# A change to a kernel

A Trainium2 kernel in raw Bass. Each change is traced through the code before it is run; then its result is given, and at the end why.

## The inputs

From the reference program:

~~~python
kernel_name = 'mk_prb_d2_jaxref_r4_2d12f4'
~~~

The reference program's inputs, by name, type and shape:

~~~text
L0_attn_x: float32 [1, 2048, 512]
L0_attn_Wqkv: float32 [512, 1536]
L0_attn_bqkv: float32 [1536]
L0_attn_Wo: float32 [512, 512]
L0_attn_bo: float32 [512]
L0_ffn_Wg: float32 [2, 512]
L0_ffn_W0a: float32 [1024, 512]
L0_ffn_b0a: float32 [1024]
L0_ffn_W0b: float32 [512, 1024]
L0_ffn_b0b: float32 [512]
L0_ffn_W1a: float32 [1024, 512]
L0_ffn_b1a: float32 [1024]
L0_ffn_W1b: float32 [512, 1024]
L0_ffn_b1b: float32 [512]
L1_attn_log_decay: float32 [16]
L1_attn_Wq: float32 [512, 512]
L1_attn_Wk: float32 [512, 512]
L1_attn_Wv: float32 [512, 512]
L1_attn_Wo: float32 [512, 512]
L1_attn_Wg1: float32 [512, 32]
L1_attn_Wg2: float32 [32, 512]
L1_attn_norm_w: float32 [512]
L1_ffn_w1: float32 [1408, 512]
L1_ffn_w2: float32 [1408, 512]
L1_ffn_w3: float32 [512, 1408]
~~~

## The kernel

This version passes the check below. Parts that the changes do not touch are left out, as marked.

~~~python
from contextlib import ExitStack
import numpy as np
import concourse.bass as bass
from concourse import mybir
F32 = mybir.dt.float32
F32R = mybir.dt.float32r
BF16 = mybir.dt.bfloat16
U32, I32 = mybir.dt.uint32, mybir.dt.int32
ALU = mybir.AluOpType
ACT = mybir.ActivationFunctionType
AX = mybir.AxisListType
P = 128
T = 2048
D = 512
KT = D // P
CH = 512
NCH = T // CH
NH = 16
HD = D // NH
HPG = P // HD
TT = CH // P
QT = T // P
NT = QT + 1
FH = 1024
FT = FH // P
GH = 1408
GT = GH // P
LN_EPS = 1e-5
NEG = -1e30
class Stage:
    def __init__(self, nc, name):
        self.nc, self.name, self.stack, self.sems = nc, name, ExitStack(), []
    def __enter__(self):
        return self
    def __exit__(self, *a):
        self.stack.__exit__(*a)
        self.nc.clear_and_free_semaphores(self.sems)
        self.nc.all_engine_barrier()
    def sb(self, name, shape, dt=F32):
        return self.stack.enter_context(self.nc.sbuf_tensor(f"{self.name}_{name}", shape, dt))
    def ps(self, name, shape):
        return self.stack.enter_context(self.nc.psum_tensor(f"{self.name}_{name}", shape, F32))
    def sem(self, name):
        self.sems.append(self.nc.alloc_semaphore(f"{self.name}_{name}"))
        return self.sems[-1]
    def block(self):
        return self.stack.enter_context(self.nc.Block())
class Chain:
    def __init__(self, eng, sem, base):
        self.eng, self.sem, self.base, self.n = eng, sem, base, 0
    def link(self, ins):
# ... lines 52 to 59 left out
        for par in range(2):
# ... lines 61 to 69 left out
class WeightSplit:
    def __init__(self, st, width, pieces, depth=4, stage=None):
        if stage is None:
            stage = [st.sb(f"wstage{i}", [P, width])[:] for i in range(depth)]
        self.pieces, self.stage, self.depth = pieces, stage, len(stage)
        self.loaded = [st.sem(f"w_loaded{i}") for i in range(self.depth)]
        self.hi_done = st.sem("w_hi_done")
        self.lo_done = st.sem("w_lo_done")
# ... lines 78 to 102 left out
class Quantizer:
    WIDTH = GH // 2
    PIECES = D * GH // P // WIDTH
    def __init__(self, st, weights):
        self.weights = weights
        self.raw = [st.sb(f"q_raw{i}", [P, self.WIDTH]) for i in range(2)]
        self.below, self.above = st.sb("q_below", [P, self.WIDTH]), st.sb("q_above", [P, self.WIDTH])
        self.out = st.sb("q_out", [P, self.WIDTH], F32R)
        self.total, self.thr = st.sb("q_total", [P, P]), st.sb("q_thr", [P, 2])
        self.loaded = [st.sem(f"q_loaded{i}") for i in range(2)]
        self.summed, self.moved, self.thr_set = st.sem("q_summed"), st.sem("q_moved"), st.sem("q_thr_set")
        self.cut, self.made, self.stored = st.sem("q_cut"), st.sem("q_made"), st.sem("q_stored")
    def run(self, pool):
        pieces = [0, 0]
        adds = [0]
        def step(ins):
            ins.then_inc(self.summed, 1)
            adds[0] += 1
            pool.wait_ge(self.summed, adds[0])
# ... lines 122 to 135 left out
        for j, (w_d, q_d, sums_d) in enumerate(self.weights):
# ... lines 137 to 163 left out
            for k in range(self.PIECES):
                n = j * self.PIECES + k
                pool.wait_ge(self.loaded[k % 2], pieces[k % 2] * 16)
                if n:
                    pool.wait_ge(self.made, n)
# ... lines 169 to 175 left out
                pool.tensor_tensor(self.out[:], self.above[:], self.below[:], ALU.subtract).then_inc(self.made, 1)
                pool.wait_ge(self.made, n + 1)
# ... lines 178 to 190 left out
    chain.link(dve.scalar_tensor_tensor(out=tmp, in0=var, scalar=eps, in1=tmp, op0=ALU.add, op1=ALU.mult))
    chain.link(dve.tensor_scalar(tmp, tmp, -0.5, 1.5, ALU.mult, ALU.add))
    chain.link(dve.tensor_tensor(out, out, tmp, ALU.mult))
class TokenNorm:
    LINKS = 5
    def __init__(self, st, x, xh, xl, ident, turned_out, eps, raw=None):
        self.raw = x if raw is None else raw
        self.x, self.xh, self.xl, self.ident, self.out, self.eps = x, xh, xl, ident, turned_out, eps
        self.halves = st.sb("ln_halves", [P, TT, 6])
        self.mv = [st.sb(f"ln_mv{i}", [P, TT, 2]) for i in range(2)]
        self.root, self.inv, self.tmp = (st.sb(n, [P, TT]) for n in ("ln_root", "ln_inv", "ln_tmp"))
        self.halved, self.counted = st.sem("ln_halved"), st.sem("ln_counted")
        self.root_ready, self.newton = st.sem("ln_root_ready"), st.sem("ln_newton")
        self.normed, self.turned = st.sem("ln_normed"), st.sem("ln_turned")
        self.xh_ready, self.xl_ready = st.sem("ln_xh_ready"), st.sem("ln_xl_ready")
# ... lines 206 to 229 left out
    def turn(self, pe, c):
        if c:
            pe.wait_ge(self.xl_ready, c * KT)
        for t in range(TT):
            pe.wait_ge(self.normed, c * TT + t + 1)
            for k in range(KT):
                ins = pe.transpose(self.out[:, k, t * P:(t + 1) * P], self.x[c % 2][:, t, k * P:(k + 1) * P], self.ident)
# ... lines 237 to 240 left out
        act.activation(self.xh[c % 2][:, k, :], self.out[:, k, :], ACT.Copy).then_inc(self.xh_ready, 1)
    def low(self, dve, c, k):
        dve.wait_ge(self.xh_ready, c * KT + k + 1)
        dve.tensor_tensor(self.xl[c % 2][:, k, :], self.out[:, k, :], self.xh[c % 2][:, k, :].bitcast(F32),
                          ALU.subtract).then_inc(self.xl_ready, 1)
class Early:
    def __init__(self, st):
        self.wah, self.wbh = st.sb("wah", [P, 2, KT * FH], F32R), st.sb("wbh", [P, 2, KT * FH], F32R)
        self.cst = st.sb("cst", [P, 3, P])
        self.ident, self.neg_q, self.neg_k = (st.sb(n, [P, P], BF16) for n in ("ident", "neg_q", "neg_k"))
    @staticmethod
    def operands(t):
        return t[0:KROWS, 1, :].rearrange("p (h t) -> p h t", h=2)
def load_queries(eng, q, p, t, qh_d, ql_d, aq_d, arrived):
    rows = slice(p * 2 * HD, (p + 1) * 2 * HD)
    for b, q_d in enumerate((qh_d, ql_d, qh_d)):
        eng.dma_start(q[b * HD:(b + 1) * HD, :, t].bitcast(F32),
                      q_d[rows, t].rearrange("(h f) t -> f h t", h=2)).then_inc(arrived, 16)
    eng.dma_start(q[QROWS:SROWS, :, t].bitcast(F32),
                  aq_d[p * 8:p * 8 + 8, t].rearrange("(h r) t -> r h t", h=2)).then_inc(arrived, 16)
def load_keys(eng, k, p, t, kh_d, kl_d, ak_d, arrived):
    rows = slice(p * 2 * HD, (p + 1) * 2 * HD)
    for b, k_d in enumerate((kh_d, kh_d, kl_d)):
        eng.dma_start(k[b * HD:(b + 1) * HD, :, t].bitcast(F32),
                      k_d[rows, t].rearrange("(h f) t -> f h t", h=2)).then_inc(arrived, 16)
# ... lines 266 to 268 left out
def normed_qkv_stage(nc, early, w_d, bqk_d, bv_d, x_d, cst_d, wg_d, diff, xn_d, qh_d, ql_d, kh_d, kl_d, v_d, alibi):
    NQK, NP = 2 * KT, 2 * KT + TT
    STATS_AT, ROOT_AT, NORM_AT, GATES_AT, TURN_AT, HIGH_AT, LOW_AT = 0, 1, 2, 4, 5, 6, 7
    with Stage(nc, "qkv") as st:
# ... lines 273 to 276 left out
        ident, eps = early.cst[:, 0, :], st.sb("eps", [P, 1])
# ... lines 278 to 280 left out
        wg, product = st.sb("wg", [P, 2, D]), st.sb("product", [P, D])
# ... lines 282 to 292 left out
        made, taken = st.sem("made"), st.sem("taken")
# ... lines 294 to 299 left out
        block = st.block()
        @block.sync
        def _(sp):
# ... lines 303 to 310 left out
            sp.dma_start(early.cst[:], cst_d).then_inc(ident_in, 16)
# ... lines 312 to 339 left out
        def _(pe):
            pe.wait_ge(ident_in, 16)
            norm.turn(pe, 0)
            for c in range(NCH):
                pe.wait_ge(norm.xl_ready, (c + 1) * KT)
                for m in range(NP):
# ... lines 346 to 360 left out
                    last.then_inc(made, 1)
# ... lines 362 to 364 left out
        def _(act):
            def xn_high(c):
                if c >= 2:
                    act.wait_ge(made, (c - 1) * NP)
# ... lines 369 to 393 left out
        def _(dve):
# ... lines 395 to 402 left out
            def gates(c):
                for t in range(TT):
# ... lines 405 to 408 left out
                    dve.tensor_tensor_reduce(out=product[:], in0=x[c % 2][:, t, :], in1=wg[:, 0, :], scale=1.0, scalar=0.0,
                                             op0=ALU.mult, op1=ALU.add, accum_out=diff[:, n:n + 1]).then_inc(gated, 1)
            dve.memset(eps[:], LN_EPS).then_inc(eps_set, 1)
            norm.stats(dve, 0, first_tile)
            norm.normalize(dve, 0)
            for k in range(KT):
                norm.low(dve, 0, k)
            dve.wait_ge(ident_in, 16)
            for i, t in enumerate((early.ident, early.neg_q, early.neg_k)):
                dve.tensor_copy(t[:], early.cst[:, i, :]).then_inc(bf_ready, 1)
            dve.wait_ge(wg_in, 16)
            dve.tensor_tensor(wg[:, 0, :], wg[:, 0, :], wg[:, 1, :], ALU.subtract).then_inc(wg_ready, 1)
            dve.wait_ge(wg_ready, 1)
            gates(0)
            dve.wait_ge(b_in, 32)
            for c in range(NCH):
                for m in range(NP):
                    dve.wait_ge(made, c * NP + m + 1)
                    if m < NQK:
# ... lines 428 to 430 left out
                        dve.tensor_scalar(full[:, m % 4, :], acc[:, m % 4, :], bqk[:, m:m + 1],
                                          float(HD) ** -0.5 if m < KT else 1.0,
# ... lines 433 to 451 left out
        @block.gpsimd
        def _(pool):
            ws.lo_all(pool)
            for j, (src, dst) in enumerate(alibi):
                rows = rounded[0:src.shape[0], :]
                pool.dma_start(rows.bitcast(F32), src).then_inc(al_in, 16)
                pool.wait_ge(al_in, 16 * j + 16)
                pool.tensor_copy(rows, rows.bitcast(F32)).then_inc(al_rounded, 1)
                pool.wait_ge(al_rounded, j + 1)
                pool.dma_start(dst, rows.bitcast(F32)).then_inc(al_stored, 16)
                pool.wait_ge(al_stored, 16 * j + 16)
QROWS, SROWS, KROWS = 3 * HD, 3 * HD + 4, 3 * HD + 6
MAIN = [(c, kt) for c in range(NCH) for kt in range(TT * (c + 1))]
UNITS = [(t, g) for t in range(QT) for g in range(t // TT + 1)]
# ... lines 466 to 473 stand in the diff
def unit_span(t, g):
# ... lines 475 to 487 stand in the diff
        self.idx, self.take = st.sb("idx", [P, NT], U32), st.sb("take", [P, NT], U32)
        self.f0, self.f1, self.expert = st.sb("f0", [P, NT]), st.sb("f1", [P, NT]), st.sb("expert", [P, NT], I32)
class Router:
    PAD, PARTS = 16, 5
    def __init__(self, st, rt, room, cst_d, ids_d, dump_d, idx_d, out):
        self.rt, self.cst_d, self.ids_d, self.dump_d, self.idx_d, self.out = rt, cst_d, ids_d, dump_d, idx_d, out
        cst, work = room
        self.cst = cst[:, 0:2 * P + NT + QT]
        self.tri, self.ones = cst[:, 0:P], cst[:, P:2 * P]
        self.starts, self.token = cst[:, 2 * P:2 * P + NT], cst[:, 2 * P + NT:2 * P + NT + QT]
        n = self.PARTS * (self.PAD + QT)
        self.counts_all = work[:, 0:n]
        self.counts = work[:, 0:n].rearrange("p (a b) -> p a b", a=self.PARTS)
        self.rank, self.place = work[:, n:n + NT], work[:, n + NT:n + NT + QT]
        self.base = work[:, n + 2 * NT:n + 2 * NT + 1]
        self.ids, self.pos = st.sb("ids", [P, QT], U32), st.sb("pos", [P, QT], U32)
        self.cst_in, self.ids_in = st.sem("route_cst_in"), st.sem("route_ids_in")
        self.cleared, self.counted = st.sem("route_cleared"), st.sem("route_counted")
        self.ranked, self.rank_taken = st.sem("route_ranked"), st.sem("route_rank_taken")
        self.step, self.placed = st.sem("route_step"), st.sem("route_placed")
        self.filled, self.scattered, self.idx_in = st.sem("route_filled"), st.sem("route_scattered"), st.sem("route_idx_in")
    def load(self, eng):
        eng.dma_start(self.cst, self.cst_d).then_inc(self.cst_in, 16)
# ... lines 511 to 530 left out
    def places(self, dve):
        rt, first = self.rt, self.counts[:, 0, self.PAD:]
        dve.wait_ge(self.ranked, 1)
        dve.tensor_copy(self.rank, self.out[:, 0:NT]).then_inc(self.rank_taken, 1)
        dve.wait_ge(self.rank_taken, 1)
        rank = self.rank[:, 0:QT]
        chain = Chain(dve, self.step, 0)
        chain.link(dve.tensor_scalar(rt.f0[:], self.starts, self.rank[:, QT:NT], None, ALU.is_lt))
        chain.link(dve.tensor_scalar(rt.f1[:], rt.f0[:], -1.0, 1.0, ALU.mult, ALU.add))
        chain.link(dve.tensor_copy(rt.expert[:], rt.f1[:]))
        chain.link(dve.tensor_reduce(self.base, rt.f0[:], AX.X, ALU.add))
        chain.link(dve.tensor_scalar(self.base, self.base, float(P), None, ALU.mult))
        chain.link(dve.tensor_tensor(self.place, self.token, rank, ALU.subtract))
        chain.link(dve.tensor_scalar(self.place, self.place, self.base, None, ALU.add))
        chain.link(dve.tensor_tensor(rank, rank, self.place, ALU.subtract))
        chain.link(dve.tensor_scalar(rank, rank, -1.0, None, ALU.add))
        chain.link(dve.tensor_tensor(rank, rank, first, ALU.mult))
        chain.link(dve.tensor_tensor(self.place, self.place, rank, ALU.add))
        dve.tensor_copy(self.pos[:], self.place).then_inc(self.placed, 1)
    def store(self, pool):
        by_place = self.idx_d.rearrange("(j p) a -> p (j a)", p=P)
        pool.wait_ge(self.ids_in, 16)
        pool.dma_start(self.idx_d, self.dump_d).then_inc(self.filled, 16)
        pool.wait_ge(self.filled, 16)
        pool.wait_ge(self.placed, 1)
        for t in range(QT):
            pool.indirect_dma_start(self.idx_d, bass.IndirectOffsetOnAxis(ap=self.pos[:, t:t + 1], axis=0),
                                    self.ids[:, t:t + 1], None).then_inc(self.scattered, 16)
        pool.wait_ge(self.scattered, QT * 16)
        pool.dma_start(self.rt.idx[:], by_place, allow_slow_non_contiguous=True).then_inc(self.idx_in, 16)
# ... lines 561 to 567 stand in the diff
        maxes = st.sb("maxes", [P, 2, QT, NCH])
        negmax = st.sb("negmax", [P, 2, TT])
        turned = st.sb("turned", [P, P])
# ... lines 571 to 578 stand in the diff
        v_in, row_in, rows_stored = ([st.sem(f"{n}{i}") for i in range(2)] for n in ("v_in", "row_in", "rows_stored"))
        unit_made, unit_taken = st.sem("unit_made"), st.sem("unit_taken")
        max_step, rows_ready = st.sem("max_step"), st.sem("rows_ready")
        scored, exped, summed = st.sem("scored"), st.sem("exped"), st.sem("summed")
        copied, stored = st.sem("copied"), [st.sem(f"stored{i}") for i in range(2)]
        block = st.block()
        MAX_LINKS = 3
        SPLIT_FROM, SPLIT_EVERY = 25, 3
        NG, NN = NPAIR * NS, NPAIR * NCH
        ws = WeightSplit(st, FH, ahead, 2)
        quantizer = Quantizer(st, ternary)
# ... lines 590 to 595 stand in the diff
        @block.sync
        def _(sp):
            def queries(p, t):
                load_queries(sp, qs[p % 2], p, t, qh_d, ql_d, aq_d, pair_in[p % 2])
            def keys(p, t):
                load_keys(sp, ks[p % 2], p, t, kh_d, kl_d, ak_d, pair_in[p % 2])
            first, late, whole = slice(0, T - CH), slice(T - CH, T), slice(0, T)
            def store(p, c):
                n = p * NCH + c
                sp.wait_ge(copied, n + 1)
                for h in range(2):
                    o, s = (HD, 0) if h == 0 else (2 * HD, 3 * HD)
                    sp.dma_start(att_d[(p * 2 + h) * HD:(p * 2 + h + 1) * HD, c * CH:(c + 1) * CH],
# ... lines 609 to 668 stand in the diff
                n = p * NCH + c
                off, _ = main_span(c, kt)
                pe.wait_ge(exped, g + 1)
                if kt == 0 and n == 1:
                    pe.wait_ge(router.rank_taken, 1)
                if kt == 0 and n >= 2:
                    pe.wait_ge(copied, n - 1)
                for h in range(2):
                    last = pe.matmul(outp[v_cols(h), c % 2, off:CH], vs[p % 2][:, kt, v_cols(h)],
                                     probs[:, g % 4, h, off:CH], start=kt == 0, stop=kt == TT * (c + 1) - 1,
                                     skip_group_check=True)
                last.then_inc(summed, 1)
# ... lines 681 to 707 stand in the diff
                n = p * NCH + c
                act.wait_ge(summed, p * NS + CHUNK_END[c])
# ... lines 710 to 750 stand in the diff
            copy_out(NPAIR - 1, NCH - 1)
            for i in range(2):
# ... lines 753 to 767 stand in the diff
                else:
                    dve.wait_ge(max_step, n * MAX_LINKS + link)
                if link == 1:
                    ins = dve.tensor_copy(split[:, 0].bitcast(F32R), negmax[:])
                if link == 2:
                    ins = dve.tensor_tensor(split[:, 1].bitcast(F32R), negmax[:], split[:, 0], ALU.subtract)
                if link == 3:
                    if n >= 2:
                        dve.wait_ge(rows_stored[n % 2], n // 2 * 64)
                    dve.transpose(rows[n % 2][:].rearrange("p t q -> p (t q)"), turned[:]).then_inc(rows_ready, 1)
                else:
# ... lines 779 to 793 stand in the diff
            for i in range(2):
                pool.memset(vs[i][:].rearrange("p t (a b) -> p t a b", b=HD)[:, :, 0:4:3, :], 1.0).then_inc(ones_set, 1)
            pool.wait_ge(exped, 1)
            router.store(pool)
            for j in range(len(ahead)):
                ws.load(pool, j)
                if j:
                    ws.lo(pool, j - 1)
            ws.lo(pool, len(ahead) - 1)
            quantizer.run(pool)
def attention_constants():
    i, j = np.arange(P)[:, None], np.arange(P)[None, :]
    cst = np.stack([np.eye(P), np.where(j > i, NEG, 0.0), np.where(i > j, NEG, 0.0)], axis=1).astype(np.float32)
    slope = np.float32([1.0 / 2 ** (h / 2) for h in range(NH)])
    hi = (slope.view(np.uint32) & np.uint32(0xFFFFF000)).view(np.float32)
    lo = slope - hi
    pos = np.arange(T, dtype=np.float32)
    one = np.ones(T, np.float32)
    q = np.stack([np.stack([-pos, hi[h] * one, -pos, lo[h] * one]) for h in range(NH)])
    k = np.stack([np.stack([hi[h] * one, pos, lo[h] * one, pos, one, one]) for h in range(NH)])
    return cst, q.reshape(NH * 4, T), k.reshape(NH * 6, T)
class ExpertWeights:
    def __init__(self, st, early, up_d, down_d, wo_d):
        self.wah, self.wbh = early.wah, early.wbh
        self.wal, self.wbl = (st.sb(n, [P, 2, KT * FH], F32R) for n in ("wal", "wbl"))
        self.woh, self.wol = st.sb("woh", [P, KT, D], F32R), st.sb("wol", [P, KT, D], F32R)
        def pieces(e):
            up = [(up_d[e][k * P:(k + 1) * P, :], slice(k * FH, (k + 1) * FH)) for k in range(KT)]
            down = [(down_d[e][f * P:(f + 1) * P, :], slice(f * D, (f + 1) * D)) for f in range(FT)]
            return ([(d, self.wah[:, e, s], self.wal[:, e, s]) for d, s in up]
                    + [(d, self.wbh[:, e, s], self.wbl[:, e, s]) for d, s in down])
        self.first, self.second = pieces(0), pieces(1)
        self.first += [(wo_d[k * P:(k + 1) * P, :], self.woh[:, k, :], self.wol[:, k, :]) for k in range(KT)]
def gather(pool, out, rows_d, rt, j):
    return pool.indirect_dma_start(out, None, rows_d, bass.IndirectOffsetOnAxis(ap=rt.take[:, j:j + 1], axis=0))
def projection_stage(nc, w, rt, xg, spread_d, xn_d, x_d, att_d, sum_d, out_d):
    HC = CH // 2
# ... lines 831 to 833 left out
    with Stage(nc, "proj") as st:
        at = [st.sb(f"at{i}", [P, KT, HC]) for i in range(2)]
# ... lines 836 to 845 left out
        made, added, stored = st.sem("made"), st.sem("added"), [st.sem(f"stored{i}") for i in range(2)]
        clamped, gathered = st.sem("clamped"), st.sem("gathered")
        block = st.block()
# ... lines 849 to 854 left out
        def _(sp):
            def load_att(n):
                if n >= 2:
                    sp.wait_ge(lo_ready, 2 * (n - 1))
                sp.dma_start(at[n % 2][:], feat(att_d)[:, :, n * HC:(n + 1) * HC]).then_inc(at_in[n % 2], 16)
# ... lines 860 to 880 left out
        def _(pe):
# ... lines 882 to 894 left out
            for n in range(NHC):
                for t in range(PER):
# ... lines 897 to 905 left out
                    last.then_inc(made, 1)
# ... lines 907 to 911 left out
        def _(act):
# ... lines 913 to 917 left out
            for n in range(NHC):
                if n >= 2:
                    act.wait_ge(made, (n - 1) * PER)
                for i, ks in enumerate(HALVES):
                    act.wait_ge(scaled, 2 * n + i + 1)
                    act.activation(ath[n % 2][:, ks, :], at[n % 2][:, ks, :], ACT.Copy).then_inc(hi_ready, 1)
# ... lines 924 to 928 left out
        def _(dve):
            def scale(n):
                dve.wait_ge(at_in[n % 2], (n // 2 + 1) * 16)
                for i, ks in enumerate(HALVES):
                    dve.wait_ge(widened, 2 * n + i + 1)
                    dve.tensor_tensor(at[n % 2][:, ks, :], at[n % 2][:, ks, :], wide[n % 2][:, ks, :], ALU.mult).then_inc(scaled, 1)
# ... lines 935 to 940 left out
            dve.tensor_scalar(rt.take[:], rt.idx[:], float(T - 1), None, ALU.min).then_inc(clamped, 1)
# ... lines 942 to 946 left out
            for n in range(NHC):
# ... lines 948 to 951 left out
                for t in range(PER):
                    i = n * PER + t
                    dve.wait_ge(made, i + 1)
                    dve.tensor_tensor(y[:, i % 4, :], y[:, i % 4, :], acc[:, i % 4, :], ALU.add).then_inc(added, 1)
        @block.gpsimd
        def _(pool):
# ... lines 958 to 965 left out
def experts_stage(nc, w, rt, xg, ident, ba_d, bb_d, bo_d, xn_d, x1a_d, x1_d):
    HT = FT // 2
    with Stage(nc, "moe") as st:
# ... lines 969 to 984 left out
        block = st.block()
        @block.sync
        def _(sp):
# ... lines 988 to 990 left out
        def _(pe):
# ... lines 992 to 1052 left out
        def _(act):
# ... lines 1054 to 1081 left out
        def _(dve):
# ... lines 1083 to 1142 left out
        def _(pool):
# ... lines 1144 to 1186 left out
def glu_stage(nc, w1_d, w2_d, w3_d, xh_d, xl_d, resid_d, out_d):
    LOAD = 3
    with Stage(nc, "glu") as st:
# ... lines 1190 to 1206 left out
        block = st.block()
        LEAD = 2 * GT
# ... lines 1209 to 1215 left out
        def _(sp):
            load_weights(sp, 0)
            for r, par, c in chunk_loop(sp):
                sp.wait_ge(downed, c * GT + GT)
                sp.dma_start(xh[par][:].bitcast(F32), tok(feat(xh_d), c)).then_inc(x_in[par], 16)
                sp.dma_start(xl[par][:].bitcast(F32), tok(feat(xl_d), c)).then_inc(x_in[par], 16)
# ... lines 1222 to 1224 left out
        def _(pe):
            pe.sem_inc(downed, LEAD)
            for r, par, c in chunk_loop(pe):
# ... lines 1228 to 1246 left out
                pe.wait_ge(x_in[par], r * 32 + 32)
# ... lines 1248 to 1255 left out
        def _(act):
# ... lines 1257 to 1259 left out
            for r, par, c in chunk_loop(act):
                def high(f):
                    n = par * GT + f
                    act.wait_ge(hid_ready, c * GT + f + 3)
                    act.wait_ge(downed, c * GT + f - 1 + LEAD)
# ... lines 1265 to 1272 left out
        def _(dve):
# ... lines 1274 to 1277 left out
            for r, par, c in chunk_loop(dve):
# ... lines 1279 to 1291 left out
                dve.wait_ge(downed, c * GT + GT + LEAD)
# ... lines 1293 to 1296 left out
        def _(pool):
# ... lines 1298 to 1304 left out
BANKS = 2
class Ring:
    READER = {"q": "act", "k": "act", "v": "act", "gk": "act", "norm": "dve", "turn": "dve", "out": "dve"}
    def __init__(self):
        order = []
        for c in range(-1, NCH + 1):
            for kind, count, late in (("q", KT, 0), ("k", KT, 0), ("v", TT, 0), ("gk", 1, 0),
                                      ("norm", TT, -1), ("out", TT, 1), ("turn", KT, 0)):
                if 0 <= c - late < NCH:
                    order += [(kind, c - late, n) for n in range(count)]
        self.order = order
        self.at = {product: i for i, product in enumerate(order)}
    def made(self, kind, c, n=0):
        return self.at[kind, c, n] + 1
    def taken(self, kind, c, n=0):
        e = self.READER[kind]
        return e, sum(self.READER[p[0]] == e for p in self.order[:self.at[kind, c, n] + 1])
    def freed(self, kind, c, n=0):
        i = self.at[kind, c, n] - BANKS
        return self.order[i] if i >= 0 else None
def lightning_stage(nc, cst_d, w_d, wg1_d, wg2_d, decay_p_d, decay_f_d, norm_w_d, x_d, zh_d, zl_d, out_d):
    with Stage(nc, "lin") as st:
        NC = 4 * P + HD + KT * P + P + 1
        cst = st.sb("cst", [P, NC])
        at = np.cumsum([0, P, P, P, P, HD, KT * P, P, 1])
        dist, causal, cpos, diag, msel, spread, ident, kpos = (cst[:, a:b] for a, b in zip(at[:-1], at[1:]))
# ... lines 1331 to 1343 left out
        kt_, kd = st.sb("kt", [P, KT, CH]), st.sb("kd", [P, KT, TT, P])
# ... lines 1345 to 1354 left out
        order = ("q", "k", "v", "g1", "o")
# ... lines 1356 to 1361 left out
        ring, upd, o = st.ps("ring", [P, BANKS, CH]), st.ps("upd", [P, CH]), st.ps("o", [P, CH])
        wide = st.ps("wide", [P, HPG, CH])
        mean_sq = upd
        s_in, zeroed, expd, masked = st.sem("s_in"), st.sem("zeroed"), st.sem("expd"), st.sem("masked")
        g2_in = st.sem("g2_in")
        scored, score_taken = st.sem("scored"), st.sem("score_taken")
# ... lines 1368 to 1371 left out
        made, taken = st.sem("made"), {e: st.sem(f"taken_{e}") for e in ("act", "dve")}
# ... lines 1373 to 1378 left out
        block = st.block()
        LINKS = 5
        rg = Ring()
        def bank(kind, c, n=0):
            return ring[:, rg.at[kind, c, n] % BANKS, :]
        def wait_taken(eng, kind, c, n=0):
            e, count = rg.taken(kind, c, n)
            eng.wait_ge(taken[e], count)
        def arrived(eng, kind, c, n=0):
            eng.wait_ge(made, rg.made(kind, c, n))
            return bank(kind, c, n)
        @block.sync
        def _(sp):
# ... lines 1392 to 1419 left out
        def _(pe):
            def slot(kind, c, n=0):
                freed = rg.freed(kind, c, n)
                if freed:
                    wait_taken(pe, *freed)
                return bank(kind, c, n)
            def projected(kind, c, n, w, x_first=False):
# ... lines 1427 to 1433 left out
                last.then_inc(made, 1)
            def norm_turn(c):
                for t in range(TT):
# ... lines 1437 to 1440 left out
                    last.then_inc(made, 1)
# ... lines 1442 to 1448 left out
            def spread_inverses(c):
                pe.wait_ge(newton, (c + 1) * LINKS)
                pe.wait_ge(score_taken, (c + 1) * NI)
                for g in range(KT):
                    rows = slice(g * HD, (g + 1) * HD)
                    last = pe.matmul(wide[:, g, :], spread[rows, g * P:(g + 1) * P], inv[rows, :], start=True, stop=True)
                last.then_inc(spread_made, 1)
            def output(c):
# ... lines 1457 to 1459 left out
                for t in range(TT):
# ... lines 1461 to 1464 left out
                    last.then_inc(made, 1)
            def gates(c):
# ... lines 1467 to 1470 left out
                for g in range(KT):
                    rows = slice(g * HD, (g + 1) * HD)
                    last = pe.matmul(wide[:, g, :], g2[rows, :], gk[rows, :], start=True, stop=True)
                last.then_inc(gate_made, 1)
            def scores(c, t):
# ... lines 1476 to 1482 left out
                for g in range(KT):
                    for h in range(HPG):
                        rows = slice(h * HD, (h + 1) * HD)
                        last = pe.matmul(wide[:, h, g * P:(g + 1) * P], kt_[rows, g, s], qt[rows, g, s],
                                         start=True, stop=True)
                last.then_inc(scored, 1)
# ... lines 1489 to 1524 left out
            for c in range(NCH):
# ... lines 1526 to 1547 left out
                last.then_inc(made, 1)
# ... lines 1549 to 1553 left out
                for g in range(KT):
# ... lines 1555 to 1558 left out
                    last.then_inc(made, 1)
# ... lines 1560 to 1569 left out
        def _(act):
            def take(dst, fn, kind, c, n=0):
                act.activation(dst, arrived(act, kind, c, n), fn).then_inc(taken["act"], 1)
# ... lines 1573 to 1578 left out
            def high(c):
                if c:
                    act.wait_ge(made, rg.made("out", c - 1, TT - 1))
# ... lines 1582 to 1589 left out
            def norm_high(c):
                if c:
                    act.wait_ge(z_stored, c * 32)
                for t in range(TT):
                    rows = arrived(act, "norm", c, t).rearrange("p (k n) -> p k n", n=P)
                    act.activation(xh[:, :, t * P:(t + 1) * P], rows, ACT.Copy).then_inc(norm.xh_ready, 1)
            act.wait_ge(s_in, 4 * 16)
            for h in range(NH):
# ... lines 1598 to 1600 left out
                act.activation(pair_decay[:, h, :], dist, ACT.Exp, scale=ld_f[:, h:h + 1]).then_inc(expd, 1)
            for g in range(KT):
                act.activation(q_decay[:, g, :], cpos, ACT.Exp, scale=ld_p[:, g:g + 1]).then_inc(expd, 1)
            act.activation(k_decay16[:], ld_f[:], ACT.Exp, scale=kpos).then_inc(expd, 1)
            act.activation(c_decay[:], ld_p[:], ACT.Exp, scale=float(P)).then_inc(expd, 1)
# ... lines 1606 to 1608 left out
            for c in range(NCH):
                if c:
                    square(c - 1)
                    act.wait_ge(scored, c * TT)
# ... lines 1613 to 1649 left out
        def _(dve):
# ... lines 1651 to 1681 left out
            def decay(c, t, g):
                n = (c * TT + t) * KT + g
                dve.wait_ge(scored, c * TT + t + 1)
# ... lines 1685 to 1707 left out
            for g in range(KT):
                s = slice(g * HPG, (g + 1) * HPG)
                dve.tensor_tensor(pair_decay[:, s, :], pair_decay[:, s, :],
                                  causal.rearrange("p (a c) -> p a c", a=1).to_broadcast([P, HPG, P]),
                                  ALU.mult).then_inc(masked, 1)
            dve.tensor_copy(k_decay[:].rearrange("p (h d) -> p h d", d=HD),
                            k_decay16[:].rearrange("p (h a) -> p h a", a=1).to_broadcast([P, NH, HD])).then_inc(masked, 1)
# ... lines 1715 to 1749 left out
        def _(pool):
# ... lines 1751 to 1772 left out
    return np.concatenate([np.asarray(a, np.float32) for a in parts], axis=1)
def build(nc, i, out):
# ... lines 1775 to 1784 left out
    with Stage(nc, "route") as st:
        rt, early = Route(st), Early(st)
# ... lines 1787 to 1799 left out
def routing_constants():
    p, c = np.arange(P)[:, None], np.arange(P)[None, :]
    token = np.arange(QT)[None, :] * P + p
    cst = np.concatenate([p <= c, np.ones((P, P)), np.broadcast_to(np.arange(NT) * P, (P, NT)), token], axis=1)
# ... lines 1804 to 1841 left out
~~~

## The check

Each version is built for the chip and then run in the instruction-level simulator with its race detector on. The run must end, and the outputs must be finite and agree with the reference within bounds. A version can fail by a data race, a semaphore race, a deadlock, NaN or inf, wrong values, a read of memory that it has not written, or a refusal by the build. The simulator fills memory that was never written with NaN and refuses most reads of bytes that still belong to an earlier tile. The race detector takes semaphore waits and drains, with what follows from them, as order. Queue order serves between TensorE's matmuls and transposes, except in the row-tile case below; on another engine it does not order a compute instruction's write after an earlier compute instruction's read, whatever the distance. It also counts as data races, when nothing orders them, two engines on one PSUM bank and 32-partition quadrant, reads included; two matmuls from different row tiles of one tiling mode into one bank and quadrant; and two Pool instructions in which different Q7 cores both read or both write the same 16 partitions, the cores being counted from each operand's start partition. A wait on an engine's compute instruction covers its earlier compute instructions. Most reads of SBUF or PSUM bytes last written under another tensor's name are refused, padding included.

## Change 1, to the kernel above

~~~diff
--- before.py
+++ after.py
@@ -466,8 +466,9 @@
 NS = len(MAIN)
 NPAIR = NH // 2
 CHUNK_END = [sum(TT * (b + 1) for b in range(c + 1)) for c in range(NCH)]
-LEAD, FIRST_LEAD = 28, 20
-MAX_LAG, STORE_LAG, FETCH_LAG, FETCH_BEFORE = 2, 2, 8, 3
+LEAD, FIRST_LEAD = 28, 16
+MAX_LAG, STORE_LAG, FETCH_LAG, FETCH_BEFORE = 1, 2, 8, 3
+SLOTS, SUM_LAG, COPY_AT = 3, 2, 2
 def main_span(c, kt):
     off = max(kt - TT * c, 0) * P
     return off, min(off, CH - 2 * P)
@@ -475,13 +476,28 @@
     width = CH if g < t // TT else (t % TT + 1) * P
     return width, max(width, 2 * P)
 def units_ahead(g):
-    return min(FIRST_LEAD + 3 * (g // 2), g + LEAD, NPAIR * NS)
+    return min(FIRST_LEAD + 3 * g // 2, g + LEAD, NPAIR * NS)
 def step_of_unit(v):
-    return -1 if v < FIRST_LEAD else next(g for g in range(0, NPAIR * NS, 2) if units_ahead(g + 2) > v)
+    return -1 if v < FIRST_LEAD else next(g for g in range(NPAIR * NS) if units_ahead(g + 1) > v)
 def first_step_of(n):
     return n // NCH * NS + (CHUNK_END[n % NCH - 1] if n % NCH else 0)
 def last_unit_of(n):
     return n // NCH * NS + CHUNK_END[n % NCH] - 1
+def on_diagonal(g):
+    c, kt = MAIN[g % NS]
+    return kt >= TT * c
+class ScoreRing:
+    def __init__(self):
+        self.order = [("unit", v) for v in range(FIRST_LEAD)]
+        for g in range(NPAIR * NS):
+            self.order.append(("score", g))
+            self.order += [("unit", v) for v in range(units_ahead(g), units_ahead(g + 1))]
+        self.at = {product: i for i, product in enumerate(self.order)}
+    def slot(self, kind, n):
+        return self.at[kind, n] % SLOTS
+    def freed(self, kind, n):
+        i = self.at[kind, n] - SLOTS
+        return self.order[i] if i >= 0 else None
 class Route:
     def __init__(self, st):
         self.diff = st.sb("diff", [P, QT])
@@ -561,7 +577,7 @@
         pool.wait_ge(self.idx_in, 16)
 def attention_stage(nc, early, aq_d, ak_d, qh_d, ql_d, kh_d, kl_d, v_d, rows_d, att_d, sum_d, rt, route_d, w, ahead, ternary):
     with Stage(nc, "att") as st:
-        cst, ident, neg_q, neg_k = early.cst, early.ident, early.neg_q, early.neg_k
+        ident, neg_q, neg_k = early.ident, early.neg_q, early.neg_k
         qs, ks = ([Early.operands(t) for t in pair] for pair in ((w.wah, w.wal), (w.wbh, w.wbl)))
         vs = [st.sb(f"vs{i}", [P, QT, 4 * HD]) for i in range(2)]
         probs = st.sb("probs", [P, 4, 2, CH])
@@ -571,8 +587,8 @@
         split = turned[:].rearrange("p (t a h) -> p a h t", t=TT, h=2)[:, 0:2]
         rows = [st.sb(f"rows{i}", [P, TT, HD]) for i in range(2)]
         att = st.sb("att", [P, 2, CH])
-        scores = st.ps("scores", [P, 2, 2, CH])
-        unit = st.ps("unit", [P, 2, CH])
+        ring = st.ps("ring", [P, SLOTS, 2, CH])
+        rg = ScoreRing()
         outp = st.ps("outp", [P, 2, CH])
         turned_set, ones_set = st.sem("turned_set"), st.sem("ones_set")
         pair_in = [st.sem(f"pair_in{i}") for i in range(2)]
@@ -590,6 +606,11 @@
         router = Router(st, rt, quantizer.raw, *route_d, outp[:, 1, :])
         def v_cols(h):
             return slice(h * 2 * HD, (h + 1) * 2 * HD)
+        def stored_at(n):
+            made = step_of_unit(min(last_unit_of(n) + MAX_LAG, NG - 1))
+            return made + STORE_LAG if made >= 0 else -1
+        def fetched_at(n):
+            return min(stored_at(n) + FETCH_LAG, first_step_of(n) - FETCH_BEFORE) if stored_at(n) >= 0 else -1
         def load_values(eng, p):
             eng.dma_start(vs[p % 2][:, :, HD:3 * HD], v_d[:, p * 2 * HD:(p + 1) * 2 * HD].rearrange(
                 "(t p) d -> p t d", p=P)).then_inc(v_in[p % 2], 16)
@@ -609,60 +630,76 @@
                                  att[o:o + HD, c % 2, :]).then_inc(stored[c % 2], 16)
                     sp.dma_start(sum_d[p * 2 + h:p * 2 + h + 1, c * CH:(c + 1) * CH], att[s:s + 1, c % 2, :]
                                  ).then_inc(stored[c % 2], 16)
+            def store_rows(n):
+                sp.wait_ge(rows_ready, n + 1)
+                for r in range(2 * 2):
+                    sp.dma_start(rows_d[n, r, :].rearrange("(t b q) -> b t q", t=TT, q=HD), rows[n % 2][r:P:HD, :, :]
+                                 ).then_inc(rows_stored[n % 2], 16)
+            def store_due(g):
+                for n in range(NN):
+                    if stored_at(n) == g:
+                        store_rows(n)
+            store_due(-1)
             queries(1, first)
             queries(1, late)
             keys(1, whole)
             load_values(sp, 1)
-            for p in range(NPAIR):
-                if p:
-                    store(p - 1, NCH - 1)
-                    if p + 1 < NPAIR:
-                        sp.wait_ge(summed, p * NS)
-                        queries(p + 1, late)
-                        keys(p + 1, whole)
-                        load_values(sp, p + 1)
-                store(p, 0)
-                store(p, 1)
-                if p + 2 < NPAIR:
+            for g in range(NG):
+                p, (c, kt) = g // NS, MAIN[g % NS]
+                store_due(g)
+                if kt == COPY_AT and g > COPY_AT:
+                    store(*divmod(p * NCH + c - 1, NCH))
+                if p and g % NS == COPY_AT and p + 1 < NPAIR:
+                    sp.wait_ge(summed, p * NS)
+                    queries(p + 1, late)
+                    keys(p + 1, whole)
+                    load_values(sp, p + 1)
+                if g % NS == NS - QT and p + 2 < NPAIR:
                     sp.wait_ge(scored, p * NS + NS - QT)
                     queries(p + 2, first)
-                store(p, 2)
             store(NPAIR - 1, NCH - 1)
         @block.tensor
         def _(pe):
-            def unit_product(v, h):
+            def slot(kind, n):
+                before = rg.freed(kind, n)
+                if before and before[0] == "unit":
+                    pe.wait_ge(unit_taken, before[1] + 1)
+                if before and before[0] == "score":
+                    pe.wait_ge(exped, before[1] + 1)
+                return ring[:, rg.slot(kind, n)]
+            def unit_product(v):
                 p, (t, g) = v // NS, UNITS[v % NS]
                 par = p % 2
                 width, cover = unit_span(t, g)
-                if p and v % NS == 0 and h == 0:
+                if p and v % NS == 0:
                     pe.wait_ge(pair_in[par], (p + 1) // 2 * 3 * LOADS * 16)
-                if v:
-                    pe.wait_ge(unit_taken, 2 * v + h - 1)
+                out = slot("unit", v)
                 diag = g == t // TT
-                last = pe.matmul(unit[:, h, 0:cover], qs[par][0:SROWS, h, t * P:(t + 1) * P],
-                                 ks[par][0:SROWS, h, g * CH:g * CH + cover], start=True, stop=not diag)
+                for h in range(2):
+                    last = pe.matmul(out[:, h, 0:cover], qs[par][0:SROWS, h, t * P:(t + 1) * P],
+                                     ks[par][0:SROWS, h, g * CH:g * CH + cover], start=True, stop=not diag)
                 if diag:
-                    last = pe.matmul(unit[:, h, width - P:width], ident[:], neg_q[:], start=False, stop=True)
+                    for h in range(2):
+                        last = pe.matmul(out[:, h, width - P:width], ident[:], neg_q[:], start=False, stop=True)
                 last.then_inc(unit_made, 1)
             def score(g):
                 p, (c, kt) = g // NS, MAIN[g % NS]
                 par, n = p % 2, p * NCH + c
                 off, start = main_span(c, kt)
+                diag = on_diagonal(g)
                 if kt == 0:
                     pe.wait_ge(row_in[n % 2], (n // 2 + 1) * 16)
                 if g % NS == 0:
                     pe.wait_ge(v_in[par], (p // 2 + 1) * 16)
                 if g == 0:
                     pe.wait_ge(ones_set, 2)
-                if g >= 2:
-                    pe.wait_ge(exped, g - 1)
+                out = slot("score", g)
                 for h in range(2):
-                    diag = kt >= TT * c
-                    last = pe.matmul(scores[:, g % 2, h, start:CH], ks[par][:, h, kt * P:(kt + 1) * P],
+                    last = pe.matmul(out[:, h, start:CH], ks[par][:, h, kt * P:(kt + 1) * P],
                                      qs[par][:, h, c * CH + start:(c + 1) * CH], start=True, stop=not diag)
-                    if diag:
-                        last = pe.matmul(scores[:, g % 2, h, off:off + P], ident[:], neg_k[:],
-                                         start=False, stop=True)
+                if diag:
+                    for h in range(2):
+                        last = pe.matmul(out[:, h, off:off + P], ident[:], neg_k[:], start=False, stop=True)
                 last.then_inc(scored, 1)
             def sums(g):
                 p, (c, kt) = g // NS, MAIN[g % NS]
@@ -681,27 +718,15 @@
             for v in range(FIRST_LEAD):
                 if v == TT:
                     router.ranks(pe)
-                for h in range(2):
-                    unit_product(v, h)
-            for g in range(0, NG, 2):
-                units = range(units_ahead(g), units_ahead(g + 2))
-                if units:
-                    unit_product(units[0], 0)
+                unit_product(v)
+            for g in range(NG):
                 score(g)
-                if units:
-                    unit_product(units[0], 1)
-                score(g + 1)
-                if units:
-                    unit_product(units[1], 0)
-                    unit_product(units[1], 1)
-                if g:
-                    sums(g - 2)
-                    sums(g - 1)
-                for v in units[2:]:
-                    unit_product(v, 0)
-                    unit_product(v, 1)
-            sums(NG - 2)
-            sums(NG - 1)
+                for v in range(units_ahead(g), units_ahead(g + 1)):
+                    unit_product(v)
+                if g >= SUM_LAG:
+                    sums(g - SUM_LAG)
+            for g in range(NG - SUM_LAG, NG):
+                sums(g)
         @block.scalar
         def _(act):
             def copy_out(p, c):
@@ -710,41 +735,28 @@
                 if n >= 2:
                     act.wait_ge(stored[c % 2], n // 2 * 64)
                 act.activation(att[:, c % 2, :], outp[:, c % 2, :], ACT.Copy).then_inc(copied, 1)
-            def store_rows(n):
-                act.wait_ge(rows_ready, n + 1)
-                for r in range(2 * 2):
-                    act.dma_start(rows_d[n, r, :].rearrange("(t b q) -> b t q", t=TT, q=HD), rows[n % 2][r:P:HD, :, :]
-                                  ).then_inc(rows_stored[n % 2], 16)
             def fetch_rows(n):
                 p, c = divmod(n, NCH)
                 act.wait_ge(rows_stored[n % 2], (n // 2 + 1) * 64)
                 act.dma_start(qs[p % 2][SROWS:SROWS + 2, :, c * CH:(c + 1) * CH].bitcast(F32),
                               rows_d[n].rearrange("(a h) q -> a h q", h=2)).then_inc(row_in[n % 2], 16)
-            def stored_at(n):
-                made = step_of_unit(min(last_unit_of(n) + MAX_LAG, NG - 1))
-                return made + STORE_LAG if made >= 0 else -1
-            def fetched_at(n):
-                return min(stored_at(n) + FETCH_LAG, first_step_of(n) - FETCH_BEFORE) if stored_at(n) >= 0 else -1
-            def move_rows(g):
-                for n in range(NN):
-                    if stored_at(n) == g:
-                        store_rows(n)
+            def fetch_due(g):
                 for n in range(NN):
                     if fetched_at(n) == g:
                         fetch_rows(n)
             router.load(act)
             load_values(act, 0)
-            move_rows(-1)
+            fetch_due(-1)
             for g in range(NG):
                 p, (c, kt) = g // NS, MAIN[g % NS]
                 off, _ = main_span(c, kt)
                 act.wait_ge(scored, g + 1)
                 if g >= 4:
                     act.wait_ge(summed, g - 3)
-                act.activation(probs[:, g % 4, :, off:CH], scores[:, g % 2, :, off:CH], ACT.Exp).then_inc(exped, 1)
-                if kt == 2 and g > 2:
-                    copy_out((g - 3) // NS, MAIN[(g - 3) % NS][0])
-                move_rows(g)
+                act.activation(probs[:, g % 4, :, off:CH], ring[:, rg.slot("score", g), :, off:CH], ACT.Exp).then_inc(exped, 1)
+                if kt == COPY_AT and g > COPY_AT:
+                    copy_out(*divmod(p * NCH + c - 1, NCH))
+                fetch_due(g)
                 piece, between = divmod(g - SPLIT_FROM, SPLIT_EVERY)
                 if g >= SPLIT_FROM and not between and piece < len(ahead):
                     ws.hi(act, piece)
@@ -753,15 +765,16 @@
                 act.wait_ge(stored[i], NN // 2 * 64)
         @block.vector
         def _(dve):
-            def take(v, h):
+            def take(v):
                 t, g = UNITS[v % NS]
                 width, _ = unit_span(t, g)
-                dve.wait_ge(unit_made, 2 * v + h + 1)
-                dve.tensor_reduce(maxes[:, h, t, g:g + 1], unit[:, h, 0:width], AX.X, ALU.max).then_inc(unit_taken, 1)
+                dve.wait_ge(unit_made, v + 1)
+                dve.tensor_reduce(maxes[:, :, t, g:g + 1], ring[:, rg.slot("unit", v), :, 0:width], AX.X, ALU.max
+                                  ).then_inc(unit_taken, 1)
             def finish_max(n, link):
                 c = n % NCH
                 if link == 0:
-                    dve.wait_ge(unit_taken, 2 * (last_unit_of(n) + 1))
+                    dve.wait_ge(unit_taken, last_unit_of(n) + 1)
                     if n:
                         dve.wait_ge(rows_ready, n)
                     ins = dve.tensor_reduce(negmax[:], maxes[:, :, c * TT:(c + 1) * TT, 0:c + 1], AX.X, ALU.max, negate=True)
@@ -779,15 +792,21 @@
                     ins.then_inc(max_step, 1)
             router.count(dve)
             dve.wait_ge(turned_set, 1)
-            link_at = {2 * last_unit_of(n) + 2 + link: (n, link) for n in range(NN) for link in range(MAX_LINKS + 1)}
-            for v in range(NG + 2):
-                if v == FIRST_LEAD:
-                    router.places(dve)
-                for h in range(2):
-                    if v < NG:
-                        take(v, h)
-                    if 2 * v + h in link_at:
-                        finish_max(*link_at[2 * v + h])
+            first_links = {last_unit_of(n): n for n in range(NN)}
+            for kind, n in rg.order:
+                if kind == "unit":
+                    if n == FIRST_LEAD:
+                        router.places(dve)
+                    take(n)
+                    if n - 1 in first_links:
+                        finish_max(first_links[n - 1], 2)
+                        finish_max(first_links[n - 1], 3)
+                    if n in first_links:
+                        finish_max(first_links[n], 0)
+                        finish_max(first_links[n], 1)
+                if (kind, n) == ("unit", NG - 1):
+                    finish_max(NN - 1, 2)
+                    finish_max(NN - 1, 3)
         @block.gpsimd
         def _(pool):
             pool.memset(turned[:], 0.0).then_inc(turned_set, 1)
~~~

### Trace

1. Hunks in order.
- Constants: `FIRST_LEAD` 20→16, `MAX_LAG` 2→1, new `SLOTS, SUM_LAG, COPY_AT = 3, 2, 2`.
- `units_ahead` and `step_of_unit` now go by single steps; new `on_diagonal` and `ScoreRing`.
- The local `cst` goes.
- `scores` (4 banks) and `unit` (2) become `ring` [P,3,2,CH].
- `stored_at`/`fetched_at` move outward.
- Sync: `store_rows` arrives from the scalar queue, and the loads and stores follow steps g.
- PE: `slot`, one `unit_made` per unit, diagonal matmuls after both heads.
- Scalar: reads ring, `fetch_due`.
- Vector: one `take` per unit, links at other places.

2. Space. Is PSUM within 8 banks? `ring` is 3·2·512·4 = 12 KiB, 6 banks; `outp` is 2 banks. Total 8, as 4+2+2 before. Each (slot, head) is one 2 KiB bank.

3. Numbers. NS = 4+8+12+16 = 40, NG = 320, NN = 32, last units 3, 11, 23, 39, 43, and so on. `units_ahead`: 16, 17, 19, 20, 22, ..., 52 at g=24, then g+28, reaching 320 at g=292. `units_ahead(0)` equals FIRST_LEAD, so `order` holds every unit once. PE emits 16 units, then `score(g)` and `range(units_ahead(g), units_ahead(g + 1))`, which is exactly `order`.

4. Ring reuse. Entry i takes slot i%3 and waits on entry i-3. score 0 is entry 16, slot 1; entry 13 is unit 13, so the wait is `unit_taken` ≥ 14. A middle trip at g=100: the order is score, unit, score, unit; score 100's predecessor three back is unit 126 (made at step 98), wait 127, and the unit after it waits `exped` for score 99. At the tail, g=319 waits `exped` ≥ 317 for score 316. `unit_taken` and `exped` are each incremented by one engine on the reading instruction itself. Reader and next writer are therefore ordered, and Scalar and Vector read one bank only in turn, each after PE's next write. No collision on the ring.

5. Accumulation. Does the new order, both heads and then both diagonals, lose partial sums? The Trainium skill's PSUM page says that a first matmul clears bits over its whole bank, and only that bank. Head 0 and head 1 sit in different banks, so `start=True` of head 1 leaves head 0's bits set, and `start=False` adds. Diagonal columns lie within what was written: `cover` ≥ `width`, `start` ≤ `off`. The increment sits on the last matmul, and PE completes in order. Sound.

6. Vector's new operand: `maxes[:, :, t, g:g+1]` is [P,2,1], the input [P,2,width] spanning two banks. The advanced-details page says one instruction may read multiple PSUM banks. It has one PSUM input and an fp32 SBUF output. Old `take` kept a trailing size-1 dimension too ([P,1] from [P,width]), so the new shape is that form with one more dimension. Columns 0:width are all written.

7. `maxes` across pairs: can unit 40 overwrite bytes that `finish_max` still reads? Link 0 increments `max_step` and link 1 follows at once, waiting `n * MAX_LINKS + 1` on the Vector queue. Every later `take` comes behind that wait. Link 0 itself waits `unit_taken` ≥ last+1, which counts units now: 4 for n=0, matching one increment per take.

8. Links. n=0: links 0,1 after unit 3; 2,3 after unit 4. The next n begins at least 4 units later, so links do not interleave and the counts 3n+1..3n+3 match. For n=31, links 0,1 follow unit 319, then the last `if` issues 2,3. None is doubled, since 318 is not in `first_links`. Link 0 still waits `rows_ready` ≥ n before rewriting negmax, and link 1 writes `split` after that.

9. Row stores and fetches. `stored_at`: -1, -1, 7, 18, 21, 26, 38, 54, 58, 66, ..., 293. `fetched_at`: -1, -1, 9, 21, 29, 34, 46, 61, 66, 74, ..., 301. First steps: 0, 4, 12, 24, 40, 44, 52, 64. Stored is never later than fetched, fetched is always before the first step, and both are monotone in n.

10. Start deadlock? Sync's `store_due(-1)` waits `rows_ready` 1 and 2, before `queries(1, ...)`. `rows_ready` 2 needs link 3 after unit 12, which lies in the 16 leading units; `unit_product` itself waits for no load for pair 0. Scalar's `fetch_due(-1)` then gets 64 on each `rows_stored`. `router.places` runs before unit 16, and PE issued `ranks` at v=4. Closed.

11. Steady deadlock? Vector's link 3 waits for the store of n-2. n=4 (unit 44, step 19) needs the store at Sync step 7; n=3 (unit 40, step 16) needs step -1; n=7 (step 52) needs 26; n=9 (step 64) needs 54. Sync's steps before those wait only for Scalar copies or scores of the same or an earlier step. At Sync step 42, `copied` ≥ 4 comes from Scalar step 42, which waits `summed` ≥ 40; `sums(39)` is issued at PE step 41. Unit 80 at step 52 needs the `keys(2)` issued at Sync step 42. Unit 40 at step 16 needs `keys(1)`, issued right after `store_due(-1)`. No cycle shows.

12. Loads over live operands. `queries(p+2, first)` waits `scored` ≥ 40p+24. Pair 0's unit 39 is made at step 15, later pairs' last unit at 40p+11, so those readers precede score 40p+23 on PE; chunk-3 scores read only the late columns. The late columns, keys and values wait `summed` ≥ 40p. `fetch_rows(8)` at step 66 writes qs[0] rows above SROWS long after pair 0's scores, and units read 0:SROWS only.

13. Semaphore ambiguity. `rows_stored[0]` for n=2 rises only after link 3 of n=2, which waited 64, so a wait for 64 is met by n=0's stores alone. `row_in[1]`: n=7 is fetched at 61, after PE waited for n=5 at score 44. `pair_in` counts per pair keep their three loads.

14. Output. `sums(g)` at step g+2 waits `exped` ≥ g+1. Exp at g waits `summed` ≥ g-3, issued at PE step g-2. `sums(12)` waits `copied` ≥ 1, done at Scalar step 6, with `summed` 4 issued at PE step 5. Copies and stores run at kt==2 for n-1 = 0..30 and once for 31. `copy_out(0,2)` at step 26 needs `store(0,0)` at Sync step 6. `sums(4)` keeps its `rank_taken` wait for outp bank 1.

15. Names. Is removed `cst` still used? The printed `attention_stage` lines use only `ident`, `neg_q`, `neg_k`; `ring`, `rg`, `NG`, `stored_at` are defined before use. `ring[:, slot]` is sliced again, as `split[:, 0]` is of an access pattern.

16. Weighing. No fault was found. The riskiest new access is the shared ring rewritten by PE after two different readers; it is closed by `slot`'s waits on `before[1] + 1` with the order taken from one list. A smaller doubt is the builder's view of the [P,2,1] reduce output. The forecast is a pass.

Verdict before the run: it passes the check (chance of passing: 88 in 100).

### Result

The version passed the check.

## Why change 1 passed

A near version produced NaN or inf:

~~~text
NonfiniteError: dt.float32@att_ring_set+1024:[[3072, 128], [1, 1024]]_acted has 775 nonfinite elements, 0.591278076171875%
~~~

From that version to this one (the hunks that bear on the fault; 9 others are left out):

~~~diff
--- before.py
+++ after.py
@@ -689,5 +686,6 @@
                 p, (c, kt) = g // NS, MAIN[g % NS]
                 par, n = p % 2, p * NCH + c
-                _, start = main_span(c, kt)
+                off, start = main_span(c, kt)
+                diag = on_diagonal(g)
                 if kt == 0:
                     pe.wait_ge(row_in[n % 2], (n // 2 + 1) * 16)
@@ -699,5 +697,8 @@
                 for h in range(2):
                     last = pe.matmul(out[:, h, start:CH], ks[par][:, h, kt * P:(kt + 1) * P],
-                                     qs[par][:, h, c * CH + start:(c + 1) * CH], start=True, stop=True)
+                                     qs[par][:, h, c * CH + start:(c + 1) * CH], start=True, stop=not diag)
+                if diag:
+                    for h in range(2):
+                        last = pe.matmul(out[:, h, off:off + P], ident[:], neg_k[:], start=False, stop=True)
                 last.then_inc(scored, 1)
             def sums(g):
@@ -773,10 +772,4 @@
                 dve.tensor_reduce(maxes[:, :, t, g:g + 1], ring[:, rg.slot("unit", v), :, 0:width], AX.X, ALU.max
                                   ).then_inc(unit_taken, 1)
-            def mask(g):
-                off, _ = main_span(*MAIN[g % NS])
-                block = probs[:, g % 4, :, off:off + P]
-                dve.wait_ge(exped, g + 1)
-                dve.tensor_tensor(block, block, keep.rearrange("p (a c) -> p a c", a=1).to_broadcast([P, 2, P]), ALU.min
-                                  ).then_inc(masked, 1)
             def finish_max(n, link):
                 c = n % NCH
@@ -836,5 +823,5 @@
 def attention_constants():
     i, j = np.arange(P)[:, None], np.arange(P)[None, :]
-    cst = np.stack([np.eye(P), np.where(j > i, NEG, 0.0), np.where(i > j, 0.0, KEEP)], axis=1).astype(np.float32)
+    cst = np.stack([np.eye(P), np.where(j > i, NEG, 0.0), np.where(i > j, NEG, 0.0)], axis=1).astype(np.float32)
     slope = np.float32([1.0 / 2 ** (h / 2) for h in range(NH)])
     hi = (slope.view(np.uint32) & np.uint32(0xFFFFF000)).view(np.float32)
~~~

The easiest place to break was the order of causal mask and exponential. The row maxima cover only unmasked keys, because the unit products add `neg_q` before `take`. A future key's score, ALiBi included, can therefore lie far above the row maximum. The diagonal line `last = pe.matmul(out[:, h, off:off + P], ident[:], neg_k[:], start=False, stop=True)` adds -1e30 to the future keys' entries of the diagonal block before Exp, which then yields 0 there. It adds because each head has its own bank; the PSUM page says `first_mm` clears only its own bank.

The near version ended the score with `stop=True`, let Exp run unmasked, and capped the result later with `keep` under `ALU.min`. The message names `att_ring` at +1024, 128 by 1024, which is slot 1 with `off` 0. In the passing version score 0 is entry 16, and 16 % 3 = 1; the near version's constants are not printed, so it is only likely that product. `_acted` fits the Exp read. The slope of head 0 is 1, and 780 key/query pairs of a 128 block lie 89 or more apart; 775 values were nonfinite, a likely match with exp overflow to inf. The deciding rule comes from the message and the check: a nonfinite value in the result of an activation, as in this Exp (`_acted`), fails, even one capped later.

The ring stays ordered because `slot` waits on the reader of the entry three back.

On a chip. No chip run of this version is shown, and a pass in the simulator leaves that open.

The trace in hindsight. The forecast was right. Step 5 came nearest to the part that the near version tests: the banks keep the heads apart, so the diagonal matmuls add, and the `scored` increment that Exp waits for sits on the last of them. It never asked what an unmasked score would do in Exp. Step 4 closed the ring reuse; its counts recompute (unit 126 at step 98, wait 127).

Step 11 is false in "wait only for Scalar copies or scores": Sync also waits `rows_ready` in `store_rows` and `summed` before the late loads. Step 11 itself treats the `sums(39)` chain, and the needed `rows_ready` is made two steps before each store due after the start, so no cycle follows.

The pass settles the doubt about the [P,2,1] reduce output for the build and simulator only.

To carry over. When a mask is placed around an exponential whose row maximum covers only unmasked entries, check that it is added before the exponential. For masks accumulated in PSUM, check also that no other group's first matmul clears that bank in between.
